# A change to a kernel

A Trainium2 kernel in raw Bass. Each change is traced through the code before it is run; then its result is given, and at the end why.

## The inputs

From the reference program:

~~~python
kernel_name = 'mk_adaln_ffn_d1_seqx_r8_4db4c5'
_drawn_inputs = setup_inputs
def setup_inputs(seed: int=0):
    np.random.seed(seed)
    _w = jnp.asarray
    def _rec_inputs():
        import jax
        import jax.numpy as jnp
        _rk = jax.random.key(seed)
        x = -7.109e-05 + 0.9999 * jax.random.normal(jax.random.fold_in(_rk, 1), (64, 32, 512), jnp.float32)
        _lenS = 32 - jax.random.randint(jax.random.fold_in(_rk, 7), (64,), 0, max(1, 32 // 4) + 1, jnp.int32)
        _lenS2 = 32 - jax.random.randint(jax.random.fold_in(_rk, 8), (64,), 0, max(1, 32 // 4) + 1, jnp.int32)
        itok_B_0_15 = jax.random.randint(jax.random.fold_in(_rk, 11), (64,), 0, 16, jnp.int32)
        return (x, itok_B_0_15)
    x, itok_B_0_15 = _rec_inputs()
    def _L0_cond_setup():
        import jax, jax.numpy as jnp
        import numpy as np
        B, C, T = (64, 32, 512)
        S, D = (16, 32)
        key = jax.random.key(seed)
        k1, k2, k3 = jax.random.split(key, 3)
        x = jax.random.normal(k1, (B, C, T), dtype=jnp.float32)
        condition = jax.random.randint(k2, (B,), 0, S, dtype=jnp.int64)
        bound = float(np.sqrt(6.0 / C))
        weights = jax.random.uniform(k3, (S, C, D), dtype=jnp.float32, minval=-bound, maxval=bound)
        return {'x': x, 'condition': condition, 'weights': weights}
    _L0_cond_all = _L0_cond_setup()
    _L0_cond_in = {k: v for k, v in _L0_cond_all.items() if k in ('weights',)}
    del _L0_cond_all
    def _L0_ffn_setup():
        import jax, jax.numpy as jnp
        import numpy as np
        BATCH, TOK, DIM, OUT = (4, 256, 512, 512)
        E, R, TOP_K = (8, 16, 2)
        SCALING = 16.0 / R
        key = jax.random.key(seed)
        ks = jax.random.split(key, 6)
        return {'x': jax.random.normal(ks[0], (BATCH, TOK, DIM), dtype=jnp.float32), 'W_base': jax.random.normal(ks[1], (OUT, DIM), dtype=jnp.float32) / np.sqrt(DIM), 'b_base': jax.random.normal(ks[2], (OUT,), dtype=jnp.float32) * 0.01, 'W_gate': jax.random.normal(ks[3], (E, DIM), dtype=jnp.float32) * 0.01, 'A': jax.random.normal(ks[4], (E, R, DIM), dtype=jnp.float32) / np.sqrt(DIM), 'B': jax.random.normal(ks[5], (OUT, OUT // OUT * R * 0 + R), dtype=jnp.float32)[None].repeat(E, 0) * 0.0 + jax.random.normal(ks[5], (E, OUT, R), dtype=jnp.float32) * 0.02}
    _L0_ffn_all = _L0_ffn_setup()
    _L0_ffn_in = {k: v for k, v in _L0_ffn_all.items() if k in ('W_base', 'b_base', 'W_gate', 'A', 'B')}
    del _L0_ffn_all
    return {'x': x, 'itok_B_0_15': itok_B_0_15, 'L0_cond_weights': _L0_cond_in['weights'], 'L0_ffn_W_base': _L0_ffn_in['W_base'], 'L0_ffn_b_base': _L0_ffn_in['b_base'], 'L0_ffn_W_gate': _L0_ffn_in['W_gate'], 'L0_ffn_A': _L0_ffn_in['A'], 'L0_ffn_B': _L0_ffn_in['B']}
def setup_inputs(seed=0):
    import zlib
    import numpy as np
    out = dict(_drawn_inputs(seed))
    spreads = {}
    factors = {'L0_ffn_b_base': 8.0}
    for name, (base, spread) in spreads.items():
        noise = np.random.default_rng([zlib.crc32(name.encode()), seed]).standard_normal(out[name].shape)
        drawn = base * np.exp(spread * noise) if base else spread * noise
        out[name] = jnp.asarray(drawn.astype(out[name].dtype))
    for name, factor in factors.items():
        out[name] = (out[name] * factor).astype(out[name].dtype)
    return out
~~~

## The kernel

This version passes the check below.

~~~python
import concourse.bass as bass
from concourse import mybir
from contextlib import ExitStack
def adaln_ffn_kernel(
    nc: bass.Bass,
    x: bass.AP,
    cond: bass.AP,
    cond_w: bass.AP,
    w_all: bass.AP,
    b_lora: bass.AP,
    bias: bass.AP,
    out: bass.AP,
):
    f32 = mybir.dt.float32
    f32r = mybir.dt.float32r
    bf16 = mybir.dt.bfloat16
    i32 = mybir.dt.int32
    u32 = mybir.dt.uint32
    ALU = mybir.AluOpType
    ACT = mybir.ActivationFunctionType
    AXIS = mybir.AxisListType
    P = 128
    BATCHES, C, D = x.shape
    Q = P // C
    TILES = BATCHES // Q
    CHUNKS = D // P
    RANKS = b_lora.shape[0]
    E = w_all.shape[1] - D - RANKS
    R = RANKS // E
    OUT = D
    ROWS = cond_w.shape[0]
    K = ROWS // P
    BASE, H, G = OUT // 2, RANKS // 2, E // 2
    HALF = BASE + H
    ALL = 2 * HALF + E
    SIDE = H + BASE + H + E
    LAST = TILES - 1
    ORDER = [(c, n) for c in range(CHUNKS) for n in range(3)]
    FIRST_ORDER = [(0, 0), (0, 1), (0, 2), (1, 0), (1, 2), (2, 0), (1, 1), (2, 2), (2, 1), (3, 0), (3, 2), (3, 1)]
    SHARED_CHUNK = 1
    STEPS = len(ORDER)
    TURN_AT, LORA_AT = 4, 9
    SECOND_MIX_AT = 4
    TAIL = LAST - 1, LAST
    STEPS_BETWEEN = 8
    TAIL_TURN_AT = 6, 9, 6
    PICKED = 2
    PICK_READY = {(0, 0): 1, (0, K // 2): 2, (1, 0): 3}
    WARM_BEFORE, WARM_BEHIND, WARM_BETWEEN, WARM_AFTER = (512, 512, 512, 256), (512, 512), (128,), ((512,), (128,))
    x_tiles = x.rearrange("(t q) c n -> t (q c) n", q=Q)
    out_tiles = out.rearrange("(t q) c n -> t (q c) n", q=Q)
    batch_cond = cond.rearrange("(q c) t -> c q t", c=C)[0, :, :]
    w_chunks = w_all.rearrange("(c p) n -> c p n", p=P)
    ctx = ExitStack()
    with ctx:
        def sb(name, shape, dt=f32):
            return ctx.enter_context(nc.sbuf_tensor(name, shape, dt))
        def ps(name):
            return ctx.enter_context(nc.psum_tensor(name, [P, 512], f32))
        def sem(name):
            return ctx.enter_context(nc.semaphore(name))
        x_sb = sb("x_sb", [P, TILES, D])
        w_raw = sb("w_raw", [P, CHUNKS, ALL])
        w_hi = sb("w_hi", [P, CHUNKS, ALL], f32r)
        w_lo = sb("w_lo", [P, CHUNKS, ALL], f32r)
        b_raw = sb("b_raw", [P, OUT])
        b_hi = sb("b_hi", [P, OUT], f32r)
        b_lo = sb("b_lo", [P, OUT], f32r)
        bias_sb = sb("bias_sb", [P, OUT])
        ones = nc.const_aps.tensor(1.0, [P, 512], bf16)
        ident = sb("ident", [P, P])
        diag_mask = sb("diag_mask", [P, Q, C])
        channel = sb("channel", [P, 1], i32)
        expert_ids = sb("expert_ids", [P, E])
        first_cond = sb("first_cond", [Q, TILES], i32)
        own_row = sb("own_row", [Q, Q])
        own_cond = sb("own_cond", [Q, PICKED, Q], bf16)
        PARTS = 3
        table = sb("table", [P, PARTS, K, C])
        table_parts = table.ap().bitcast(bf16).rearrange("p s k (d h) -> p s k d h", h=2)[:, :, :, :, 1]
        row_less_channel = sb("row_less_channel", [P, K, C])
        pick = sb("pick", [P, PICKED, K, Q, C], bf16)
        cond_sb = sb("cond_sb", [P, TILES], i32)
        row_ids = sb("row_ids", [P, TILES], i32)
        mixw = sb("mixw", [P, TILES, C])
        mix = [sb(f"mix{i}", [P, Q, C]) for i in range(2)]
        y_hi = [sb(f"y_hi{i}", [P, D], f32r) for i in range(2)]
        y_lo = [sb(f"y_lo{i}", [P, D], f32r) for i in range(2)]
        hw = [sb(f"hw{i}", [P, RANKS]) for i in range(2)]
        hwT_hi = [sb(f"hwT_hi{i}", [P, P], f32r) for i in range(2)]
        hwT_lo = [sb(f"hwT_lo{i}", [P, P], f32r) for i in range(2)]
        top = sb("top", [P, 8])
        top_ids = sb("top_ids", [P, 8], u32)
        one_hot = sb("one_hot", [P, 2, E])
        second = sb("second", [P, 1])
        total = sb("total", [P, 1])
        weight = sb("weight", [P, 1])
        route = sb("route", [P, E])
        y_ps = [ps(f"y_ps{i}") for i in range(2)]
        main_ps = [ctx.enter_context(nc.psum_tensor(f"main_ps{i}", [P, 2, 512], f32)) for i in range(2)]
        hwT_ps = [ps(f"hwT_ps{i}") for i in range(2)]
        cond_ps = main_ps[1][:, 1, 0:PICKED * Q].rearrange("p (t q) -> p t q", t=PICKED)
        picked_ps = [main_ps[t][:, 0, 0:PARTS * C].rearrange("p (s d) -> p s d", s=PARTS) for t in range(PICKED)]
        x_landed = [sem(f"x_landed{t}") for t in range(TILES)]
        mixw_landed = [sem(f"mixw_landed{t}") for t in range(PICKED, TILES)]
        first_cond_landed = sem("first_cond_landed")
        cond_landed = sem("cond_landed")
        table_landed = sem("table_landed")
        w_landed = [sem(f"w_landed{c}") for c in range(CHUNKS)]
        b_landed = sem("b_landed")
        bias_landed = sem("bias_landed")
        own_row_ready = sem("own_row_ready")
        row_less_channel_ready = sem("row_less_channel_ready")
        table_part_ready = sem("table_part_ready")
        channel_ready = sem("channel_ready")
        cleared = sem("cleared")
        mask_cleared = sem("mask_cleared")
        mask_ready = sem("mask_ready")
        experts_ready = sem("experts_ready")
        ident_ready = sem("ident_ready")
        own_cond_ready = sem("own_cond_ready")
        cond_spread = sem("cond_spread")
        pick_ready = sem("pick_ready")
        picked = sem("picked")
        first_mixw_ready = sem("first_mixw_ready")
        rows_ready = sem("rows_ready")
        mix_ready = sem("mix_ready")
        xb_ready = sem("xb_ready")
        w_hi_ready = sem("w_hi_ready")
        w_rest_ready = sem("w_rest_ready")
        w_lo_ready = sem("w_lo_ready")
        b_hi_ready = sem("b_hi_ready")
        b_lo_ready = sem("b_lo_ready")
        first_y_done = sem("first_y_done")
        first_y_hi_ready = sem("first_y_hi_ready")
        first_y_lo_ready = sem("first_y_lo_ready")
        y_done = sem("y_done")
        y_hi_ready = sem("y_hi_ready")
        y_lo_ready = sem("y_lo_ready")
        main_done = sem("main_done")
        top_ready = sem("top_ready")
        ids_ready = sem("ids_ready")
        one_hot_ready = sem("one_hot_ready")
        second_ready = sem("second_ready")
        total_ready = sem("total_ready")
        weight_ready = sem("weight_ready")
        hw_ready = sem("hw_ready")
        hwT_done = sem("hwT_done")
        hwT_hi_ready = sem("hwT_hi_ready")
        hwT_lo_ready = sem("hwT_lo_ready")
        base_done = sem("base_done")
        result_ready = sem("result_ready")
        stored = sem("stored")
        def side_sums(t):
            return main_ps[t % 2][:, 1, 0:SIDE]
        def base_sums(t):
            return [main_ps[t % 2][:, 0, 0:BASE], main_ps[t % 2][:, 1, H:H + BASE]]
        def two_runs(of, step, count):
            first = of[:, 0:count]
            return bass.AP(first.tensor, first.offset, [first.ap[0], [step, 2], [1, count]])
        def first_halves():
            for h, bank in enumerate((y_ps[0], hwT_ps[0])):
                f = slice(h * D // 2, (h + 1) * D // 2)
                yield bank[:, 0:D // 2], y_hi[0][:, f], y_lo[0][:, f]
        block = ctx.enter_context(nc.Block())
        @block.sync
        def _(sp):
            def load_x(t):
                sp.dma_start(x_sb[:, t, :], x_tiles[t, :, :]).then_inc(x_landed[t], 16)
            def load_w(c):
                sp.dma_start(w_raw[:, c, :], w_chunks[c, :, :]).then_inc(w_landed[c], 16)
            sp.dma_start(first_cond[:, :], batch_cond).then_inc(first_cond_landed, 16)
            load_x(0)
            load_w(0)
            load_x(1)
            load_w(1)
            load_w(2)
            load_w(3)
            sp.dma_start(b_raw[:, :], b_lora).then_inc(b_landed, 16)
            load_x(2)
            sp.wait_ge(mixw_landed[0], 16)
            sp.dma_start(bias_sb[:, :], bias.to_broadcast([P, OUT])).then_inc(bias_landed, 16)
            load_x(3)
            for t in range(LAST):
                if t + 4 < TILES:
                    sp.wait_ge(y_done, t + 2)
                    load_x(t + 4)
                sp.wait_ge(result_ready, t + 1)
                sp.dma_start(out_tiles[t, :, :], x_sb[:, t, :]).then_inc(stored, 16)
            sp.wait_ge(result_ready, TILES + 1)
            sp.dma_start(out_tiles[LAST, :, 0:BASE], x_sb[:, LAST, 0:BASE]).then_inc(stored, 16)
            sp.wait_ge(stored, 16 * (TILES + 1))
        @block.gpsimd
        def _(pool):
            pool.memset(own_row[:, :], 0.0).then_inc(cleared, 1)
            pool.wait_ge(cleared, 1)
            pool.affine_select(out=own_row[:, :], in_=own_row[:, :], compare_op=ALU.not_equal,
                               fill=float(C), base=0, pattern=[[-1, Q]], channel_multiplier=1)\
                .then_inc(own_row_ready, 1)
            pool.iota(row_less_channel[:, :, :], [[1, K], [-1, C]], base=0, channel_multiplier=K,
                      allow_small_or_imprecise_dtypes=True).then_inc(row_less_channel_ready, 1)
            pool.wait_ge(own_row_ready, 1)
            pool.wait_ge(row_less_channel_ready, 1)
            for q in range(Q):
                last = pool.iota(channel[q * C:(q + 1) * C, :], [[0, 1]], base=0, channel_multiplier=1)
            last.then_inc(channel_ready, 1)
            pool.wait_ge(channel_ready, 1)
            pool.wait_ge(table_part_ready, 1)
            pool.tensor_tensor(table[:, 2, :, :], table[:, 1, :, :], table_parts[:, 1, :, :],
                               ALU.subtract).then_inc(table_part_ready, 1)
            def gather(t):
                pool.indirect_dma_start(mixw[:, t, :], None, cond_w,
                                        bass.IndirectOffsetOnAxis(row_ids[:, t:t + 1], 0))\
                    .then_inc(mixw_landed[t - PICKED], 16)
            pool.wait_ge(rows_ready, 1)
            gather(2)
            gather(3)
            pool.memset(ident[:, :], 0.0).then_inc(cleared, 1)
            pool.wait_ge(cleared, 2)
            pool.affine_select(out=ident[:, :], in_=ident[:, :], compare_op=ALU.not_equal, fill=1.0,
                               base=0, pattern=[[-1, P]], channel_multiplier=1).then_inc(ident_ready, 1)
            pool.iota(expert_ids[:, :], [[1, E]], base=0, channel_multiplier=0,
                      allow_small_or_imprecise_dtypes=True).then_inc(experts_ready, 1)
            for t in range(4, TILES):
                pool.wait_ge(y_done, t - 2)
                gather(t)
        @block.scalar
        def _(act):
            def split_w(c):
                act.wait_ge(w_landed[c], 16)
                n = slice(0, HALF if c == SHARED_CHUNK else ALL)
                act.activation(w_hi[:, c, n], w_raw[:, c, n], ACT.Copy).then_inc(w_hi_ready, 1)
            def split_y(t):
                act.wait_ge(y_done, t + 1)
                if t >= 2:
                    act.wait_ge(main_done, t - 1)
                act.activation(y_hi[t % 2][:, :], y_ps[t % 2][:, :], ACT.Copy).then_inc(y_hi_ready, 1)
            def exp_second(t):
                act.wait_ge(top_ready, t + 1)
                act.activation(second[:, :], top[:, 0:1], ACT.Exp, bias=top[:, 1:2], scale=-1.0)\
                    .then_inc(second_ready, 1)
            def split_hwT(t):
                act.wait_ge(hwT_done, t + 1)
                if t >= 2:
                    act.wait_ge(base_done, t - 1)
                act.activation(hwT_hi[t % 2][:, :], hwT_ps[t % 2][:, 0:P], ACT.Copy)\
                    .then_inc(hwT_hi_ready, 1)
            act.dma_start(table[:, 0, :, :], cond_w.rearrange("(p k) d -> p k d", k=K)).then_inc(table_landed, 16)
            act.dma_start(cond_sb[:, :], cond).then_inc(cond_landed, 16)
            split_w(0)
            for (y, hi, _), done, ready in zip(first_halves(), (first_y_done, y_done),
                                               (first_y_hi_ready, y_hi_ready)):
                act.wait_ge(done, 1)
                act.activation(hi, y, ACT.Copy).then_inc(ready, 1)
            split_w(1)
            split_w(2)
            split_w(3)
            split_y(1)
            act.wait_ge(b_landed, 16)
            act.activation(b_hi[:, :], b_raw[:, :], ACT.Copy).then_inc(b_hi_ready, 1)
            for t in range(1, TILES):
                exp_second(t - 1)
                if t < LAST:
                    split_y(t + 1)
                split_hwT(t - 1)
            exp_second(LAST)
            split_hwT(LAST)
            act.wait_ge(result_ready, TILES)
            act.dma_start(out_tiles[LAST, :, BASE:OUT], x_sb[:, LAST, BASE:OUT]).then_inc(stored, 16)
        @block.vector
        def _(dve):
            dve.memset(diag_mask[:, :, :], 0.0).then_inc(mask_cleared, 1)
            dve.wait_ge(mask_cleared, 1)
            for q in range(Q):
                last = dve.memset(diag_mask[q * C:(q + 1) * C, q, :], 1.0)
            last.then_inc(mask_ready, 1)
            dve.wait_ge(first_cond_landed, 16)
            dve.wait_ge(own_row_ready, 1)
            dve.tensor_tensor(own_cond[:, :, :], own_row[:, :].unsqueeze(1).to_broadcast([Q, PICKED, Q]),
                              first_cond[:, 0:PICKED].unsqueeze(2).to_broadcast([Q, PICKED, Q]),
                              ALU.mult).then_inc(own_cond_ready, 1)
            dve.wait_ge(table_landed, 16)
            dve.tensor_tensor(table[:, 1, :, :], table[:, 0, :, :], table_parts[:, 0, :, :],
                              ALU.subtract).then_inc(table_part_ready, 1)
            dve.wait_ge(row_less_channel_ready, 1)
            dve.wait_ge(cond_spread, 1)
            def compare(t, rows):
                shape = [P, rows.stop - rows.start, Q, C]
                dve.tensor_tensor(pick[:, t, rows, :, :],
                                  cond_ps[:, t, :].unsqueeze(1).unsqueeze(3).to_broadcast(shape),
                                  row_less_channel[:, rows, :].unsqueeze(2).to_broadcast(shape),
                                  ALU.is_equal).then_inc(pick_ready, 1)
            compare(0, slice(0, K // 2))
            compare(0, slice(K // 2, K))
            compare(1, slice(0, K))
            def select(t):
                if t < PICKED:
                    dve.wait_ge(picked, t + 1)
                    dve.tensor_reduce(mixw[:, t, :], picked_ps[t].rearrange("p s d -> p d s"), AXIS.X, ALU.add)\
                        .then_inc(first_mixw_ready, 1)
                    dve.wait_ge(first_mixw_ready, t + 1)
                    dve.wait_ge(mask_ready, 1)
                else:
                    dve.wait_ge(mixw_landed[t - PICKED], 16)
                if t >= 2:
                    dve.wait_ge(y_done, t - 1)
                dve.tensor_tensor(mix[t % 2][:, :, :],
                                  mixw[:, t, :].unsqueeze(1).to_broadcast([P, Q, C]),
                                  diag_mask[:, :, :], ALU.mult).then_inc(mix_ready, 1)
            def low_w(c):
                dve.wait_ge(w_hi_ready, c + 1)
                dve.tensor_tensor(w_lo[:, c, :], w_raw[:, c, :], w_hi[:, c, :].bitcast(f32),
                                  ALU.subtract).then_inc(w_lo_ready, 1)
            def high_w_rest():
                dve.wait_ge(w_landed[SHARED_CHUNK], 16)
                dve.tensor_copy(w_hi[:, SHARED_CHUNK, HALF:ALL], w_raw[:, SHARED_CHUNK, HALF:ALL])\
                    .then_inc(w_rest_ready, 1)
                dve.wait_ge(w_rest_ready, 1)
            def low_b():
                dve.wait_ge(b_hi_ready, 1)
                dve.tensor_tensor(b_lo[:, :], b_raw[:, :], b_hi[:, :].bitcast(f32), ALU.subtract)\
                    .then_inc(b_lo_ready, 1)
            def low_y(t):
                dve.wait_ge(y_hi_ready, t + 1)
                dve.tensor_tensor(y_lo[t % 2][:, :], y_ps[t % 2][:, :], y_hi[t % 2][:, :].bitcast(f32),
                                  ALU.subtract).then_inc(y_lo_ready, 1)
            def route_tile(t, h, logits):
                dve.wait_ge(main_done, t + 1)
                if t >= 1:
                    dve.wait_ge(second_ready, t)
                dve.max(top[:, :], logits).then_inc(top_ready, 1)
                dve.wait_ge(top_ready, t + 1)
                dve.max_index(top_ids[:, :], top[:, :], logits).then_inc(ids_ready, 1)
                dve.wait_ge(ids_ready, t + 1)
                dve.tensor_tensor(one_hot[:, :, :],
                                  expert_ids[:, :].unsqueeze(1).to_broadcast([P, 2, E]),
                                  top_ids[:, 0:2].unsqueeze(2).to_broadcast([P, 2, E]),
                                  ALU.is_equal).then_inc(one_hot_ready, 1)
                dve.wait_ge(second_ready, t + 1)
                dve.tensor_scalar(total[:, :], second[:, :], 1.0, None, ALU.add).then_inc(total_ready, 1)
                dve.wait_ge(one_hot_ready, t + 1)
                if t >= 1:
                    dve.wait_ge(hw_ready, t)
                dve.scalar_tensor_tensor(out=route[:, :], in0=one_hot[:, 1, :], scalar=second[:, 0:1],
                                         in1=one_hot[:, 0, :], op0=ALU.mult, op1=ALU.add)
                dve.wait_ge(total_ready, t + 1)
                dve.reciprocal(weight[:, :], total[:, :]).then_inc(weight_ready, 1)
                dve.wait_ge(weight_ready, t + 1)
                dve.scalar_tensor_tensor(
                    out=hw[t % 2][:, :].rearrange("p (h e r) -> p h e r", h=2, e=G),
                    in0=h.rearrange("p h (e r) -> p h e r", e=G),
                    scalar=weight[:, 0:1],
                    in1=route[:, :].rearrange("p (h e) -> p h e", h=2).unsqueeze(3).to_broadcast([P, 2, G, R]),
                    op0=ALU.mult, op1=ALU.mult).then_inc(hw_ready, 1)
            def low_hwT(t):
                dve.wait_ge(hwT_hi_ready, t + 1)
                dve.tensor_tensor(hwT_lo[t % 2][:, :], hwT_ps[t % 2][:, 0:P], hwT_hi[t % 2][:, :].bitcast(f32),
                                  ALU.subtract).then_inc(hwT_lo_ready, 1)
            def add_bias(t):
                if t == 0:
                    dve.wait_ge(bias_landed, 16)
                dve.wait_ge(y_done, t + 1)
                dve.tensor_tensor(x_sb[:, t, :], x_sb[:, t, :], bias_sb[:, :], ALU.add).then_inc(xb_ready, 1)
            def finish(t, sums):
                tile = x_sb[:, t, :].rearrange("p (h n) -> p h n", h=2)
                dve.tensor_tensor(tile, sums, tile, ALU.add).then_inc(result_ready, 1)
            select(0)
            dve.wait_ge(cond_landed, 16)
            dve.wait_ge(channel_ready, 1)
            dve.scalar_tensor_tensor(out=row_ids[:, :], in0=cond_sb[:, :], scalar=float(C),
                                     in1=channel[:, 0:1].to_broadcast([P, TILES]),
                                     op0=ALU.mult, op1=ALU.add).then_inc(rows_ready, 1)
            select(1)
            low_w(0)
            for (y, hi, lo), have, ready in zip(first_halves(), (first_y_hi_ready, y_hi_ready),
                                                (first_y_lo_ready, y_lo_ready)):
                dve.wait_ge(have, 1)
                dve.tensor_tensor(lo, y, hi.bitcast(f32), ALU.subtract).then_inc(ready, 1)
            high_w_rest()
            low_w(1)
            low_w(2)
            low_w(3)
            low_y(1)
            select(2)
            dve.wait_ge(experts_ready, 1)
            def route_tail(t):
                side = side_sums(t)
                route_tile(t, two_runs(side, H + BASE, H), side[:, SIDE - E:SIDE])
            for t in range(1, LAST):
                before = main_ps[(t - 1) % 2]
                route_tile(t - 1, before[:, :, BASE:HALF], before[:, 1, HALF:HALF + E])
                if t == 1:
                    low_b()
                if t + 2 < TILES:
                    select(t + 2)
                if t < LAST - 1:
                    low_hwT(t - 1)
                    low_y(t + 1)
                else:
                    low_y(t + 1)
                    low_hwT(t - 1)
                if t < LAST - 2:
                    add_bias(t - 1)
                if t == LAST - 3:
                    add_bias(LAST - 3)
                if t == LAST - 2:
                    add_bias(LAST - 2)
                    add_bias(LAST - 1)
                if t == LAST - 1:
                    add_bias(LAST)
                dve.wait_ge(base_done, t)
                dve.wait_ge(xb_ready, t)
                finish(t - 1, before[:, :, 0:BASE])
            route_tail(LAST - 1)
            low_hwT(LAST - 1)
            route_tail(LAST)
            dve.wait_ge(base_done, LAST)
            dve.wait_ge(xb_ready, TILES)
            finish(LAST - 1, two_runs(main_ps[(LAST - 1) % 2].ap().rearrange("p h n -> p (h n)"), 512 + H, BASE))
            low_hwT(LAST)
            for i, half in enumerate((1, 0)):
                n = slice(half * BASE, (half + 1) * BASE)
                dve.wait_ge(base_done, LAST + i + 1)
                dve.tensor_tensor(x_sb[:, LAST, n], base_sums(LAST)[half], x_sb[:, LAST, n],
                                  ALU.add).then_inc(result_ready, 1)
        @block.tensor
        def _(pe):
            def warm_up(columns):
                for n in columns:
                    pe.matmul(hwT_ps[1][:, 0:n], ones[:, 0:P], ones[:, 0:n], start=True, stop=True)
            def mix_tile(t):
                pe.wait_ge(mix_ready, t + 1)
                pe.wait_ge(x_landed[t], 16)
                if t >= 2:
                    pe.wait_ge(y_lo_ready, t - 1)
                for c in range(CHUNKS):
                    f = slice(c * P, (c + 1) * P)
                    dst = y_ps[t % 2][:, f]
                    if t == 0 and c >= CHUNKS // 2:
                        dst = hwT_ps[0][:, (c - CHUNKS // 2) * P:(c - CHUNKS // 2 + 1) * P]
                    last = pe.matmul(dst, x_sb[:, t, f], mix[t % 2][:, :, :], start=True, stop=True)
                    if t == 0 and c == CHUNKS // 2 - 1:
                        last.then_inc(first_y_done, 1)
                last.then_inc(y_done, 1)
            def operands(c, n, t):
                y, w = ((y_hi, w_hi), (y_hi, w_lo), (y_lo, w_hi))[n]
                return y[t % 2][:, c * P:(c + 1) * P], w[:, c, :]
            def main_step(t, i, c, n):
                y, w = operands(c, n, t)
                for half in range(2):
                    n_cols = HALF + half * E
                    last = pe.matmul(main_ps[t % 2][:, half, 0:n_cols], y,
                                     w[:, half * HALF:half * HALF + n_cols],
                                     start=i == 0, stop=i == STEPS - 1)
                if i == STEPS - 1:
                    last.then_inc(main_done, 1)
            def turn(t):
                pe.wait_ge(hw_ready, t + 1)
                if t >= 2:
                    pe.wait_ge(hwT_lo_ready, t - 1)
                pe.transpose(hwT_ps[t % 2][:, 0:P], hw[t % 2][:, :], ident[:, :]).then_inc(hwT_done, 1)
            def lora(t, sums):
                pe.wait_ge(hwT_lo_ready, t + 1)
                for n, (h, w) in enumerate(((hwT_hi, b_hi), (hwT_hi, b_lo), (hwT_lo, b_hi))):
                    for half in range(2):
                        last = pe.matmul(sums[half], h[t % 2][:, :],
                                         w[:, half * BASE:(half + 1) * BASE],
                                         start=False, stop=n == 2, skip_group_check=True)
                last.then_inc(base_done, 1)
            warm_up(WARM_BEFORE)
            pe.wait_ge(own_cond_ready, 1)
            pe.matmul(cond_ps, ones[0:Q, 0:P], own_cond[:, :, :], start=True, stop=True).then_inc(cond_spread, 1)
            warm_up(WARM_BEHIND)
            pe.wait_ge(table_part_ready, PARTS - 1)
            for t in range(PICKED):
                for k in range(K):
                    if (t, k) in PICK_READY:
                        pe.wait_ge(pick_ready, PICK_READY[t, k])
                    last = pe.matmul(picked_ps[t], pick[:, t, k, :, :], table_parts[:, :, k, :],
                                     start=k == 0, stop=k == K - 1)
                    if (t, k) == (0, K // 2 - 1):
                        warm_up(WARM_BETWEEN)
                last.then_inc(picked, 1)
                warm_up(WARM_AFTER[t])
            mix_tile(0)
            mix_tile(1)
            for i, (c, n) in enumerate(FIRST_ORDER):
                if n == 0:
                    pe.wait_ge(w_hi_ready, c + 1)
                    if c == SHARED_CHUNK:
                        pe.wait_ge(w_rest_ready, 1)
                if n == 1:
                    pe.wait_ge(w_lo_ready, c + 1)
                if i == 0:
                    pe.wait_ge(first_y_hi_ready, 1)
                if (c, n) == (0, 2):
                    pe.wait_ge(first_y_lo_ready, 1)
                if (c, n) == (CHUNKS // 2, 0):
                    pe.wait_ge(y_lo_ready, 1)
                main_step(0, i, c, n)
            pe.wait_ge(ident_ready, 1)
            for t in range(1, LAST - 1):
                if t > 1:
                    mix_tile(t + 1)
                if t == 1:
                    pe.wait_ge(y_hi_ready, 2)
                else:
                    pe.wait_ge(y_lo_ready, t + 1)
                    pe.wait_ge(result_ready, t - 1)
                for i, (c, n) in enumerate(ORDER):
                    if t == 1 and (c, n) == (0, 2):
                        pe.wait_ge(y_lo_ready, 2)
                    if i == SECOND_MIX_AT and t == 1:
                        mix_tile(2)
                    if i == TURN_AT:
                        turn(t - 1)
                    if i == LORA_AT:
                        if t == 1:
                            pe.wait_ge(b_lo_ready, 1)
                        lora(t - 1, [main_ps[(t - 1) % 2][:, half, 0:BASE] for half in range(2)])
                    main_step(t, i, c, n)
            def side_step(t, i):
                y, w = operands(*ORDER[i], t)
                last = pe.matmul(side_sums(t), y, w[:, BASE:ALL], start=i == 0, stop=i == STEPS - 1)
                if i == STEPS - 1:
                    last.then_inc(main_done, 1)
            def base_step(t, i):
                y, w = operands(*ORDER[i], t)
                pe.matmul(base_sums(t)[0], y, w[:, 0:BASE], start=i == 0, stop=i == STEPS - 1)
            one, two = TAIL
            mix_tile(two)
            pe.wait_ge(y_lo_ready, one + 1)
            pe.wait_ge(result_ready, one - 1)
            for i in range(STEPS):
                if i == TAIL_TURN_AT[0]:
                    turn(one - 1)
                side_step(one, i)
            lora(one - 1, [main_ps[(one - 1) % 2][:, half, 0:BASE] for half in range(2)])
            for i in range(STEPS_BETWEEN):
                base_step(one, i)
            pe.wait_ge(y_lo_ready, two + 1)
            pe.wait_ge(result_ready, two - 1)
            for i in range(STEPS):
                if i == TAIL_TURN_AT[1]:
                    turn(one)
                side_step(two, i)
            for i in range(STEPS_BETWEEN, STEPS):
                base_step(one, i)
            lora(one, base_sums(one))
            for i in range(STEPS):
                if i == TAIL_TURN_AT[2]:
                    turn(two)
                base_step(two, i)
            pe.wait_ge(hwT_hi_ready, TILES)
            for half in (1, 0):
                n = slice(half * BASE, (half + 1) * BASE)
                for k, (h, w) in enumerate(((hwT_hi, b_hi), (hwT_hi, b_lo), (hwT_lo, b_hi))):
                    if half == 1 and k == 2:
                        pe.wait_ge(hwT_lo_ready, TILES)
                    last = pe.matmul(base_sums(two)[half], h[two % 2][:, :], w[:, n], start=False, stop=k == 2,
                                     skip_group_check=True)
                last.then_inc(base_done, 1)
def kernel(**inputs):
    import numpy as np
    import concourse.bacc as bacc
    from concourse import mybir as mb
    from concourse.bass_utils import run_bass_kernel_spmd as run
    batches, channels, features = inputs["x"].shape
    quarter = 128 // channels
    ranks = inputs["L0_ffn_A"].shape[0] * inputs["L0_ffn_A"].shape[1]
    half_out, half_e = features // 2, inputs["L0_ffn_A"].shape[0] // 2
    base, gate = np.asarray(inputs["L0_ffn_W_base"]), np.asarray(inputs["L0_ffn_W_gate"])
    down, up = np.asarray(inputs["L0_ffn_A"]), np.asarray(inputs["L0_ffn_B"])
    columns = []
    for h in range(2):
        experts = slice(h * half_e, (h + 1) * half_e)
        columns += [base[h * half_out:(h + 1) * half_out], down[experts].reshape(-1, features)]
    arrays = {
        "x": inputs["x"],
        "cond": np.repeat(np.asarray(inputs["itok_B_0_15"]).reshape(-1, quarter).T, channels, axis=0),
        "cond_w": inputs["L0_cond_weights"].reshape(-1, channels),
        "w_all": np.concatenate(columns + [gate], axis=0).T,
        "b_lora": up.transpose(0, 2, 1).reshape(ranks, -1),
        "bias": inputs["L0_ffn_b_base"].reshape(1, -1),
    }
    arrays = {name: np.ascontiguousarray(a) for name, a in arrays.items()}
    nc = bacc.Bacc("TRN2", target_bir_lowering=False, num_devices=1)
    args = [nc.dram_tensor(name, a.shape, mb.dt.from_np(a.dtype), kind="ExternalInput").ap()
            for name, a in arrays.items()]
    out = nc.dram_tensor("out", (batches, channels, features), mb.dt.float32, kind="ExternalOutput").ap()
    adaln_ffn_kernel(nc, *args, out)
    r = run(nc, [arrays], core_ids=[0])
    return r.results[0]["out"]
~~~

## The check

Each version is built for the chip and then run in the instruction-level simulator with its race detector on. The run must end, and the outputs must be finite and agree with the reference within bounds. A version can fail by a data race, a semaphore race, a deadlock, NaN or inf, wrong values, a read of memory that it has not written, or a refusal by the build. The simulator fills memory that was never written with NaN and refuses most reads of bytes that still belong to an earlier tile.

## Change 1, to the kernel above

~~~diff
--- before.py
+++ after.py
@@ -172,7 +172,6 @@
             sp.dma_start(first_cond[:, :], batch_cond).then_inc(first_cond_landed, 16)
             load_x(0)
             load_w(0)
-            load_x(1)
             load_w(1)
             load_w(2)
             load_w(3)
@@ -197,17 +196,19 @@
             pool.affine_select(out=own_row[:, :], in_=own_row[:, :], compare_op=ALU.not_equal,
                                fill=float(C), base=0, pattern=[[-1, Q]], channel_multiplier=1)\
                 .then_inc(own_row_ready, 1)
+            pool.dma_start(x_sb[:, 1, :], x_tiles[1, :, :]).then_inc(x_landed[1], 16)
             pool.iota(row_less_channel[:, :, :], [[1, K], [-1, C]], base=0, channel_multiplier=K,
                       allow_small_or_imprecise_dtypes=True).then_inc(row_less_channel_ready, 1)
             pool.wait_ge(own_row_ready, 1)
             pool.wait_ge(row_less_channel_ready, 1)
+            pool.wait_ge(table_part_ready, 1)
+            pool.tensor_tensor(table[:, 2, :, :], table[:, 1, :, :], table_parts[:, 1, :, :],
+                               ALU.subtract).then_inc(table_part_ready, 1)
             for q in range(Q):
                 last = pool.iota(channel[q * C:(q + 1) * C, :], [[0, 1]], base=0, channel_multiplier=1)
             last.then_inc(channel_ready, 1)
             pool.wait_ge(channel_ready, 1)
-            pool.wait_ge(table_part_ready, 1)
-            pool.tensor_tensor(table[:, 2, :, :], table[:, 1, :, :], table_parts[:, 1, :, :],
-                               ALU.subtract).then_inc(table_part_ready, 1)
+            pool.wait_ge(table_part_ready, 2)
             def gather(t):
                 pool.indirect_dma_start(mixw[:, t, :], None, cond_w,
                                         bass.IndirectOffsetOnAxis(row_ids[:, t:t + 1], 0))\
~~~

### Trace

1. The diff, hunk by hunk.
- Hunk 1: `load_x(1)` leaves the SP queue. It touches `x_sb[:, 1, :]` and `x_landed[1]`.
- Hunk 2a: `pool.dma_start(x_sb[:, 1, :], x_tiles[1, :, :]).then_inc(x_landed[1], 16)` is added on GpSimd, between the `own_row` affine_select and the `row_less_channel` iota.
- Hunk 2b: `wait_ge(table_part_ready, 1)` and the subtract into `table[:, 2]` move ahead of the four `channel` iotas.
- Hunk 2c: `pool.wait_ge(table_part_ready, 2)` is added after `wait_ge(channel_ready, 1)`.

2. Constants: C=32, Q=4, TILES=16, D=512, ROWS=16·32=512, K=4, PARTS=3, PICKED=2.

3. Is the moved DMA legal? Source `x_tiles[1]` is DRAM, [128, 512] fp32, with rows of 2048 contiguous bytes. The destination is SBUF fp32 of the same shape, with no cast, no transpose and no PSUM operand. The Trainium skill, "DMA: Bandwidth & Descriptors", lists direct DMAs issued from GpSimd as the software-descriptor path and says all 16 engines post their +1 there, so the count reaches 16 only when all data has landed.

4. Is `x_landed[1]` still single-sourced? `load_x(t)` on SP now runs for t=0, 2, 3, and for t+4 with t=0..11, that is 4..15. Tile 1 is loaded only by GpSimd. One DMA increments `x_landed[1]`, from 0 to 16. The removed line was a bare `dma_start`, so no wait leaves SP with it.

5. Readers and writers of `x_sb[:, 1, :]`.
- `mix_tile(1)`: `pe.wait_ge(x_landed[t], 16)` precedes the matmuls that read it.
- `add_bias(1)` runs in the DVE loop at t=2 after `dve.wait_ge(y_done, t + 1)`, value 2. That value comes from the last matmul of `mix_tile(1)`, which follows the landing.
- `finish(1)` waits for `xb_ready` ≥ 2, and the store waits for `result_ready` ≥ 2.
Every access descends from the wait on `x_landed[1]`.

6. Neighbours of the new DMA on GpSimd. The affine_select writes `own_row`; the iota writes `row_less_channel`. Neither overlaps `x_sb`. No wait stands between the DMA and `wait_ge(cleared, 1)`, which GpSimd's own memset meets, so the load cannot stall on another engine. The later gathers write `mixw` and use their own `mixw_landed` semaphores. Descriptor writing can be held while a DVE instruction owns the shared port; that delay ends with the instruction.

7. Can the earlier wait on `table_part_ready` ≥ 1 form a cycle? DVE posts that increment from its subtract into `table[:, 1]`. Before it DVE waits on `mask_cleared` (its own), `first_cond_landed` (SP's first DMA), `own_row_ready` and `table_landed` (ACT's first DMA). `own_row_ready` is posted by the affine_select, which GpSimd issues before the wait. Nothing in that list needs `channel_ready`. DVE's `wait_ge(channel_ready, 1)` comes after `select(0)`, well past the increment. The chain is open.

8. The downstream chain. PE waits `table_part_ready` ≥ PARTS−1 = 2, met by the GpSimd subtract, now earlier. PE then waits `pick_ready` 1 and 2, from DVE compares that need `row_less_channel_ready` and `cond_spread`, both already obtainable. `picked` = 1 releases `select(0)`. DVE then needs `channel_ready`, posted after the iotas, which need only the wait of step 7. DVE posts `rows_ready`; GpSimd waits on it and issues `gather(2)`, `gather(3)`. No back edge appears.

9. Semaphore `table_part_ready` has two incrementers. Could a wait be met by either? Value 1 can come only from DVE, because GpSimd's subtract is issued behind `wait_ge(table_part_ready, 1)`. Value 2 needs both. The new `wait_ge(table_part_ready, 2)` asks for the final value, which GpSimd's own subtract supplies on completion. There is no third increment and no clear.

10. Data of the moved subtract. It reads `table[:, 1]` and `table_parts[:, 1]`, the upper halves of the same words, written by DVE and covered by the wait for 1. It writes `table[:, 2]`, read only by the pick matmuls after the wait for 2. Operands are SBUF and unchanged.

11. Same-engine order. The Trainium skill, "GPSIMD Engine Reference", warns that consecutive Pool instructions are no barrier between the cores. The subtract touches `table`; the following iotas write `channel[0:32]`, `[32:64]`, `[64:96]`, `[96:128]` and read nothing, so no bytes are shared. The single increment on the last iota covers the four iotas as before; the loop text, the `channel_ready` waits and the reader `row_ids` are untouched, and only an unrelated instruction now precedes them. With both self-waits, the subtract and the last iota have completed before the gathers.

12. Weighing. No race, cycle, unwritten read or illegal operand was found, and arithmetic is unchanged. The riskiest new access is the GpSimd-issued write of `x_sb[:, 1, :]`, closed by `pe.wait_ge(x_landed[t], 16)` in `mix_tile(1)`. The version is expected to pass.

Verdict before the run: it passes the check (chance of passing: 90 in 100).

### Result

The version failed with a data race.

~~~text
RaceCondition: Serialization hazard (Pool instruction with Q7 core 2 writing SBUF partitions 32-47 then Pool instruction with Q7 core 0 writing SBUF partitions 32-47): the earlier instruction is Pool instruction #10 and engine Pool is only synchronized with Pool instructions through #9 when the current instruction issues; two Q7 cores both reading, or both writing, the same 16 SBUF partitions at the same time can corrupt data and hang the Pool engine (seen on trn2 hardware). Make the Pool engine wait for the earlier instruction's completion before it issues the current one.
Earlier instruction:
I-132 :  PL TensorTensor wait:S[table_part_ready]>=1 out=[dt.float32@table_set+256:[[384, 128], [1, 128]]] in=[dt.float32@table_set+128:[[384, 128], [1, 128]], dt.bfloat16@table_set+257:[[768, 128], [2, 128]]] op=AluOpType.subtract  update:S[table_part_ready]++1
Current instruction:
I-134 :  PL Iota out=[dt.int32@channel_set+32:[[1, 32], [1, 1]]] pattern=[[0, 1]] base=0 channel_multiplier=1 
~~~

## Trying a fix

The message pairs the Pool subtract into `table[:, 2, :, :]` (#10, I-132) with the `channel` iota for q=1 (I-134, offset 32). Q7 cores are counted from an operand's start partition. The subtract starts at 0, so core 2 serves partitions 32-47; the iota starts at 32, so core 0 serves them. Pool is synchronized only through #9. Step 11 looked for shared bytes, while the hazard is two cores on the same 16 partitions. Change 1 set it off by moving the subtract ahead of the iotas and placing `pool.wait_ge(table_part_ready, 2)` behind them. The repair can wait for the subtract before the first iota of the loop, and so before the one for q=1: q=2 and q=3 shift cores likewise. Moving that wait keeps the new order and still covers the gathers.

~~~diff
--- before.py
+++ after.py
@@ -205,9 +205,9 @@
             pool.tensor_tensor(table[:, 2, :, :], table[:, 1, :, :], table_parts[:, 1, :, :],
                                ALU.subtract).then_inc(table_part_ready, 1)
+            pool.wait_ge(table_part_ready, 2)
             for q in range(Q):
                 last = pool.iota(channel[q * C:(q + 1) * C, :], [[0, 1]], base=0, channel_multiplier=1)
             last.then_inc(channel_ready, 1)
             pool.wait_ge(channel_ready, 1)
-            pool.wait_ge(table_part_ready, 2)
             def gather(t):
                 pool.indirect_dma_start(mixw[:, t, :], None, cond_w,
~~~

Count 2 needs both the DVE and the Pool subtract, so every iota issues after #10 has completed. The subtract needs nothing behind the wait, so no cycle forms. The four iotas cover separate partitions, and `pool.wait_ge(channel_ready, 1)` still precedes the later Pool work. The remaining risk is a fault of the moved `x_sb[:, 1, :]` load that the first message hid; its readers wait for `x_landed[1]`, so that risk looks small. Chance of passing: 94 in 100.

The patched version passed the check.

The run confirms that the moved wait closes the reported hazard and that no second fault was hidden behind it in this check; the patched version was not run on a chip. The patch cures the fault and keeps both moves of change 1. It gives up only the overlap of the subtract with the `channel` iotas. The moved `x_sb[:, 1, :]` load passed together with the rest and was not tested alone.

## Why change 1 failed

The rule comes from the message: two Q7 cores may not both read, or both write, the same 16 partitions at once. Shared bytes are not required.

Before the change, `pool.wait_ge(row_less_channel_ready, 1)` drained the full-width iota ahead of the loop, and `pool.wait_ge(channel_ready, 1)` stood between the iotas and the subtract.

The message reports corruption and hangs seen on trn2, so a run on a chip could be harmed; no such run is shown.

The trace in hindsight. Step 11 visited the pair and closed it wrongly with "so no bytes are shared". It assumed that byte overlap is the only hazard between Pool instructions, and it never asked which core serves partitions 32-47 when an instruction starts at partition 32.

It also called the subtract "only an unrelated instruction" without listing which waits the move removed from between the two. No Pool instruction reads `row_less_channel` or `channel`, so the waits `pool.wait_ge(row_less_channel_ready, 1)` and `pool.wait_ge(channel_ready, 1)` protect no Pool read; they likely stood there as serialization. The new wait for 2 came after the loop, too late for this pair.

Step 12 was therefore false on "No race" and named the wrong riskiest access. Steps 7 and 9, on the cycle and on the two increments of `table_part_ready`, hold, and the patched version rests on them.

To carry over. When a GpSimd compute instruction is moved next to others, count the cores from the start partition of each operand. Where two different cores would both read, or both write, the same 16 partitions, a wait on the earlier instruction's completion or an explicit drain must stand between the two, even where they touch different tensors. Instructions on separate partitions, like the four `channel` iotas, do not need it for this hazard. Self-waits on Pool whose data Pool does not read there may be such fences, so list which pairs lose them.
